# A change to a kernel

A Trainium2 kernel in raw Bass. Each change is traced through the code before it is run; then its result is given, and at the end why.

## The inputs

The reference program's inputs, by name, type and shape:

~~~text
x: float32 [64, 32, 256]
itok_B_1_198: int32 [64]
itok_B_0_6: int32 [64]
itok_Bx257_0_4111: int32 [64, 257]
itok_B_37_3939: int32 [64]
itok_B_0_3: int32 [64]
L0_cond_weights: float32 [200, 32, 32]
L0_ffn_W1: float32 [1024, 256]
L0_ffn_W2: float32 [256, 1024]
L0_ffn_W3: float32 [1024, 256]
L1_cond_W: float32 [256, 256]
L1_cond_A: float32 [8, 16, 256]
L1_cond_Bm: float32 [8, 256, 16]
L1_cond_scalings: float32 [8]
L1_ffn_gate: float32 [256, 32]
L1_ffn_gate_up_proj: float32 [32, 256, 192]
L1_ffn_down_proj: float32 [32, 96, 256]
L2_cond_Wq: float32 [256, 256]
L2_cond_Wk: float32 [128, 256]
L2_cond_Wv: float32 [128, 256]
L2_cond_Wo: float32 [256, 256]
L2_cond_q_norm_scale: float32 [32]
L2_cond_k_norm_scale: float32 [32]
L2_cond_k_blocks: float32 [4112, 4, 16, 32]
L2_cond_v_blocks: float32 [4112, 4, 16, 32]
L2_ffn_Wr: float32 [256, 1]
L2_ffn_br: float32 [1]
L2_ffn_W1: float32 [256, 1024]
L2_ffn_b1: float32 [1024]
L2_ffn_W2: float32 [1024, 256]
L2_ffn_b2: float32 [256]
L3_cond_W_base: float32 [256, 256]
L3_cond_Wt: float32 [256, 256]
L3_cond_A: float32 [4, 16, 256]
L3_cond_B_w: float32 [4, 256, 16]
L3_cond_Wp: float32 [256, 256]
L3_cond_scaling: float32 [4]
L3_ffn_gate_w: float32 [8, 256]
L3_ffn_w1: float32 [8, 352, 256]
L3_ffn_w2: float32 [8, 256, 176]
L3_ffn_shared_gate_up_w: float32 [1408, 256]
L3_ffn_shared_down_w: float32 [256, 704]
L3_ffn_shared_gate_w: float32 [1, 256]
~~~

## The kernel

This version passes the check below. Parts that the changes do not touch are left out, as marked.

~~~python
from contextlib import ExitStack
import numpy as np
import concourse.bass as bass
from concourse import mybir
ALU = mybir.AluOpType
ACT = mybir.ActivationFunctionType
F32 = mybir.dt.float32
BF16 = mybir.dt.bfloat16
FR = mybir.dt.float32r
I32 = mybir.dt.int32
X = mybir.AxisListType.X
P = 128
B, S, D = 64, 32, 256
T = B * S
KD = D // P
NT = T // P
CH = 512
NCH = T // CH
TPC = CH // P
BPT, BPC = P // S, CH // S
H0 = 1024
E1, K1, F1 = 32, 4, 96
E3, K3, F3, FS = 8, 2, 176, 704
R = 16
G, GS, HD = 4, 2, 32
BLOCK, WINDOW, NBLK, NROWS = 16, 128, 257, 4112
WB = WINDOW // BLOCK + S // BLOCK + 1
WK = WB * BLOCK
NEWB = S // BLOCK + 1
SEGS = NEWB * B
WG = 8
WGR = WG * WB
ROW = BLOCK * 2 * G * HD
KW = G * HD
SEL = 4
H2 = 1024
EPS = 1e-6
FAR = float(2 ** 17)
MASKED = -1e30
def pieces(total):
    return [min(P, total - a) for a in range(0, total, P)]
class Moe:
    def __init__(self, experts, chosen, shared, rank, total, step0, chunk0, acc0, piece0, split_down, high0):
        self.E, self.K, self.Z = experts, chosen, rank
        self.EW = experts + shared
        self.RW = self.EW + self.EW % 2
        self.shared = shared
        self.total = total
        self.widths = pieces(total)
        self.M = len(self.widths)
        self.step0, self.chunk0, self.acc0, self.piece0 = step0, chunk0, acc0, piece0
        self.split_down, self.high0 = split_down, high0
        self.links = 18 if shared else 16
M0 = H0 // P
SLOTS = 3
# ... lines 56 to 59 left out
TAIL_LINKS = 17
O_CREDIT = 16
MAGIC = 1.5 * 2 ** 23
TWO_PI_HI = 6.28125
TWO_PI_LO = float(2 * np.pi - 6.28125)
def constants():
# ... lines 66 to 72 left out
    seg_j, seg_b = np.repeat(np.arange(NEWB), B), np.tile(np.arange(B), NEWB)
    c = np.arange(WK)
    sel_t, sel_b = np.repeat(np.arange(TPC), BPT * SEL), np.tile(np.repeat(np.arange(BPT), SEL), TPC)
    def rows(x):
        return np.broadcast_to(np.asarray(x, np.float32).reshape(1, -1), (P, np.size(x)))
    late = {
# ... lines 79 to 87 left out
        "rank": rows(np.tile(np.arange(SEL), TPC * BPT)),
# ... lines 89 to 103 left out
    def sels(L, owner):
        x = np.zeros((P, L.M * P), np.float32)
        for j in range(3):
            x[j * L.EW + owner, np.arange(L.total)] = 1
        return x
# ... lines 109 to 115 left out
    def pack(d):
        at, out, o = {}, [], 0
        for name, x in d.items():
            x = np.asarray(x, np.float32).reshape(P, -1)
            at[name] = (o, x.shape[1])
            o += x.shape[1]
            out.append(x)
        return at, np.ascontiguousarray(np.concatenate(out, axis=1))
    return pack(late), pack(first), pack(cast)
class Chain:
    def __init__(self, eng, sem, base=0):
        self.eng, self.sem, self.base, self.n = eng, sem, base, 0
    def link(self, ins):
        self.n += 1
        ins.then_inc(self.sem, 1)
        self.eng.wait_ge(self.sem, self.base + self.n)
def build(nc, a):
    (late_at, _), (first_at, _), (cast_at, _) = constants()
    with ExitStack() as ctx:
        base = {}
        def sb(name, shape, dt=F32):
            base[name] = -(-nc.sbuf_base // 32) * 32
            return ctx.enter_context(nc.sbuf_tensor(name, shape, dt))
        def rounded(name, host, word, shape):
            assert word % 8 == 0
            return nc.alloc_sbuf_tensor_at(name, [P] + shape, FR, offset=base[host] + 4 * word).ap()
        def sem(name):
            return ctx.enter_context(nc.semaphore(name))
        ps = ctx.enter_context(nc.psum_tensor("ps", [P, 8, 512], F32))
        newblk = nc.dram_tensor("newblk", (SEGS, ROW), F32).ap()
        tab_d = nc.dram_tensor("tab_d", (B, WB), F32).ap()
        dest_d = nc.dram_tensor("dest_d", (B, NEWB * BLOCK), F32).ap()
        tok_d = nc.dram_tensor("tok_d", (B, S), I32).ap()
        xT = sb("xT", [P, KD, T])
        yT = sb("yT", [P, KD, T])
        qT = yT
        big = sb("big", [P, 2 * KD * N3 + L3.M * D])
        l1_gate = big[:, 0:KD * N1].rearrange("p (k n) -> p k n", k=KD)
# ... lines 154 to 156 left out
        l3_down = big[:, 2 * KD * N3:].rearrange("p (m n) -> p m n", n=D)
        stage = big[:, 0:2 * ROW].rearrange("p (j n) -> p j n", j=2)
        rest = big[:, 2 * ROW:]
        early = sb("early", [P, 12288])
        l0_w1 = early[:, 0:2048].rearrange("p (k n) -> p k n", k=KD)
        l0_w3 = early[:, 2048:4096].rearrange("p (k n) -> p k n", k=KD)
        l0_down = early[:, 4096:6144].rearrange("p (m n) -> p m n", n=D)
        w2mix = early[:, 6144:8192].rearrange("p (c n) -> p c n", n=D)
        xrows = early[:, 8192:12288].rearrange("p (i n) -> p i n", n=D)
        l1_down = early[:, 6144:12288].rearrange("p (m n) -> p m n", n=D)
        kvw = early[:, 0:ROW].rearrange("p (o n) -> p o n", o=BLOCK)
        halves = [early[:, ROW:2 * ROW], big[:, 2 * KD * N3:2 * KD * N3 + ROW]]
        kv2 = [x[:, j * (ROW // 2):(j + 1) * (ROW // 2)].rearrange("p (h b n) -> p h b n", h=2, b=BPT)
               for x in halves for j in range(2)]
        scr = early[:, 2 * ROW:3 * ROW]
        qkn = scr[:, 0:1536]
        sqr = scr[:, 1536:3072]
        kvrow = scr[:, 3072:4096].rearrange("p (t n) -> p t n", t=TPC)
        KTs = scr[:, 0:352].rearrange("p (s n) -> p s n", s=2)
        Pex = scr[:, 352:1056].rearrange("p (s h n) -> p s h n", s=2, h=2)
        Pn = scr[:, 1056:1760].rearrange("p (s h n) -> p s h n", s=2, h=2)
        PTs = scr[:, 1760:2784].rearrange("p (s h n) -> p s h n", s=2, h=2)
        Qbd = scr[:, 3072:4096].rearrange("p (s b n) -> p s b n", s=2, b=2)
        acol = scr[:, 2784:2800].rearrange("p (a s h) -> p a s h", a=4, s=2)
        mid = sb("mid", [P, 6144])
        F = {n: mid[:, 3072 + o:3072 + o + w] for n, (o, w) in first_at.items()}
        first_n = sum(w for _, w in first_at.values())
        assert 3072 + first_n <= 6144
        seen = mid[:, 0:3072]
        wqkv = mid[:, 0:1024].rearrange("p (k n) -> p k n", k=KD)
        wo = mid[:, 1024:1536].rearrange("p (g n) -> p g n", g=GS)
        w21 = mid[:, 1536:3584].rearrange("p (k n) -> p k n", k=KD)
        w22 = mid[:, 3584:5632].rearrange("p (m n) -> p m n", n=D)
# ... lines 190 to 201 left out
        C = {n: late[:, o:o + w] for n, (o, w) in late_at.items()}
        ident = C["ident"]
        identb = sb("identb", [P, P], BF16)
        tselb = sb("tselb", [P, BPT, P], BF16)
        selb = sb("selb", [P, L1.M * P], BF16)
        maskb = sb("maskb", [P, NT * WK], BF16)
        cosb = sb("cosb", [P, NT, HD // 2])
        sinb = sb("sinb", [P, NT, HD // 2])
        gain = sb("gain", [P, (G * GS + G) * HD])
        wr = sb("wr", [P, D])
        b21 = sb("b21", [P, H2 // P])
# ... lines 213 to 216 left out
        small3 = sb("small3", [P, KD, D + L3.RW])
        work = sb("work", [P, 2560])
        silu = work[:, 0:1536].rearrange("p (s n) -> p s n", s=SLOTS)
        hid = [work[:, 1536:2048], work[:, 2048:2560], mid[:, 4096:4608]]
        hidh = [rounded("hidh0", "work", 1536, [CH]), rounded("hidh1", "work", 2048, [CH]),
                rounded("hidh2", "mid", 4096, [CH])]
# ... lines 223 to 227 left out
        ycur = sb("ycur", [P, KD, CH])
# ... lines 229 to 253 left out
        kcol = sb("kcol", [P, 2, TPC * 12])
# ... lines 255 to 274 left out
        tok_i = sb("tok_i", [P, NT], I32)
        seg_i = sb("seg_i", [P, 2], I32)
        cur_i = sb("cur_i", [P, 3 * TPC], I32)
# ... lines 278 to 290 left out
        def split_matmul(out, weights, rows, start, stop):
            (wh, wl), (xh, xl) = weights, rows
            for n, (w, x) in enumerate(((wh, xh), (wh, xl), (wl, xh))):
                last = nc.tensor.matmul(out, w, x, start=start and n == 0,
                                        stop=stop and n == 2)
            return last
        def pe_gate_up(m, w, gate, up, ylow=ylow1):
            cols = slice(m * P, m * P + w)
            for bank, weights in ((m % 2, gate), (2 + m % 2, up)):
                for k in range(KD):
                    last = split_matmul(ps[0:w, bank, :], [x[:, cols] for x in weights[k]],
                                        (yhigh[:, k, :], ylow[:, k, :]), k == 0, k == KD - 1)
            last.then_inc(s["gu_ready"], 1)
        def pe_down(pe, m, w, down, split, step, last_m, high=hidh):
            pe.wait_ge(s["hid_ready"], step + m + 1)
            for d in range(KD):
                cols = slice(d * P, (d + 1) * P)
                if not split:
                    last = nc.tensor.matmul(ps[:, 6 + d, :], down[0:w, m, cols], hid[m % SLOTS][0:w, :],
                                            start=(m == 0), stop=(m == last_m))
                else:
                    last = split_matmul(ps[:, 6 + d, :], [x[0:w, m, cols] for x in down],
                                        (high[m % SLOTS][0:w, :], hidl[0:w, m % SLOTS, :]), m == 0, m == last_m)
            if m == last_m:
                last.then_inc(s["acc_ready"], 1)
        def act_high(act, m, w, step, high=hidh):
            act.wait_ge(s["hfull_ready"], step + m + 1)
            nc.scalar.activation(high[m % SLOTS][0:w, :], silu[0:w, m % SLOTS, :], ACT.Copy)\
                .then_inc(s["hhigh_ready"], 1)
        def dve_low(dve, m, w, step, high=hidh):
            dve.wait_ge(s["hhigh_ready"], step + m + 1)
            nc.vector.tensor_tensor(hidl[0:w, m % SLOTS, :], silu[0:w, m % SLOTS, :], high[m % SLOTS][0:w, :],
                                    ALU.subtract).then_inc(s["hid_ready"], 1)
        def act_silu(act, m, w, step):
            act.wait_ge(s["gu_ready"], step + m + 1)
            nc.scalar.activation(silu[0:w, m % SLOTS, :], ps[0:w, m % 2, :], ACT.Silu).then_inc(s["silu_ready"], 1)
        def dve_residual(dve, tc, acc0):
            dve.wait_ge(s["acc_ready"], tc + acc0 + 1)
            for d in range(KD):
                cols = xT[:, d, bass.ds(tc * CH, CH)]
                last = nc.vector.tensor_tensor(cols, ps[:, 6 + d, :], cols, ALU.add)
            last.then_inc(s["acc_used"], 1)
        def moe_pe(pe, L, tc, wbase, wa, wb, gate, up, down):
            step, n, piece = tc * L.M + L.step0, tc + L.chunk0, tc * L.M + L.piece0
# ... lines 335 to 355 left out
            def spread(m):
                w = L.widths[m]
                nc.tensor.matmul(ps[0:w, 4 + m % 2, :], selb[0:3 * L.EW, m * P:m * P + w], partsT[0:3 * L.EW, :],
                                 start=True, stop=True).then_inc(s["w_ready"], 1)
            high = hidh3 if L.shared else hidh
            for m in range(L.M):
# ... lines 362 to 364 left out
                if m == 1:
# ... lines 366 to 373 left out
                    spread(1)
                    pe.wait_ge(s["acc_used"], tc + L.acc0)
                if m >= 2:
                    if L.split_down:
# ... lines 378 to 384 left out
        def moe_act(act, L, tc):
            step, n = tc * L.M + L.step0, tc + L.chunk0
            act.wait_ge(s["y_ready"], n + 1)
            for d in range(KD):
                last = nc.scalar.activation(yhigh[:, d, :], ps[:, 2 + d, :], ACT.Copy)
            last.then_inc(s["ycur_ready"], 1)
            act.wait_ge(s["shifted"], n + 1)
            last = nc.scalar.activation(rt[1][:, 0:TPC * L.E], rt[0][:, 0:TPC * L.E], ACT.Exp)
            if L.shared:
                last = nc.scalar.activation(rcol[:, 3, :], rcol[:, 4, :], ACT.Exp, scale=-1.0)
            last.then_inc(s["exp_ready"], 1)
            act_silu(act, 0, L.widths[0], step)
            act_silu(act, 1, L.widths[1], step)
            act.wait_ge(s["partsT_ready"], n + 1)
            nc.scalar.activation(partsT[0:3 * L.EW, :], ps[:, 5, :].bitcast(BF16)[0:3 * L.EW, 0:CH],
                                 ACT.Copy).then_inc(s["partsT_used"], 1)
            for m in range(2, L.M):
                if L.split_down:
                    for h in range(0 if m == 2 else m - 1, m):
                        act_high(act, h, L.widths[h], tc * L.M + L.high0, hidh3)
                act_silu(act, m, L.widths[m], step)
            if L.split_down:
                act_high(act, L.M - 1, L.widths[-1], tc * L.M + L.high0, hidh3)
        def moe_dve(dve, L, li, tc, chain_sem):
# ... lines 409 to 421 left out
            E, EW = L.E, L.EW
            flat = TPC * E
            def tiles(x, e=E):
                return x[:, 0:TPC * e].rearrange("p (t e) -> p t e", t=TPC)
            def over(col, e=E):
                return col.broadcast_to([P, TPC, e])
# ... lines 428 to 430 left out
            nc.vector.sem_inc(s["passed"], 1)
# ... lines 432 to 478 left out
        rows16 = newblk.rearrange("s (o n) -> (s o) n", n=2 * KW)
        SC = 1.0 / 16.0
        block = ctx.enter_context(nc.Block())
        @block.sync
        def _(sp):
# ... lines 484 to 490 left out
            sp.dma_start(early[:, 0:4096], a["w13"]).then_inc(s["w0"], 16)
            sp.dma_start(xT[:, :, :], a["xT"]).then_inc(s["x"], 16)
            for dst, name in ((small1, "small1"), (b1s, "b1"), (small3, "small3"), (adapt_i, "adapt"),
                              (adapt_s, "adapt_s")):
# ... lines 495 to 511 left out
            with nc.allow_non_contiguous_dma(reason="2048 words"):
                sp.dma_start(tok_i[:, :], tok_d.rearrange("(i b) t -> (b t) i", b=BPT)).then_inc(s["tokld"], 16)
            sp.wait_ge(s["seggot"], 32)
            sp.dma_start(newblk[0:P, :], stage[:, 0, :]).then_inc(s["segst"], 16)
            sp.dma_start(newblk[P:SEGS, :], stage[0:B, 1, :]).then_inc(s["segst"], 16)
            sp.wait_ge(s["segst"], 32)
            sp.wait_ge(s["tokst"], 1)
            sp.dma_start(l1_gate, a["gate1"]).then_inc(s["big1"], 16)
            sp.dma_start(l1_up, a["up1"]).then_inc(s["big1"], 16)
            sp.wait_ge(s["acc_used"], NCH)
            sp.dma_start(l1_down, a["down1"]).then_inc(s["down1"], 16)
            sp.wait_ge(s["acc_used"], 2 * NCH)
            sp.dma_start(mid[:, 0:1024], a["l2w"][:, 0:1024]).then_inc(s["wqkv"], 16)
            k0 = first_at["key"][0]
            assert first_at["keyless"][0] == k0 + WK
            sp.dma_start(early[:, 7168:7168 + 2 * WK], a["first"][:, k0:k0 + 2 * WK]).then_inc(s["keys"], 16)
            sp.dma_start(mid[:, 1024:5632], a["l2w"][:, 1024:5632]).then_inc(s["l2w"], 16)
            sp.dma_start(big[:, 0:2 * KD * N3], a["gu3"]).then_inc(s["big3"], 16)
            with sp.Fori(0, NCH) as tc:
                for t in range(TPC):
                    slot = t % 2
                    sp.wait_ge(s["gnew0" if slot == 0 else "gnew1"], (tc * 2 + t // 2 + 1) * 16)
                    nc.sync.sem_inc(s["passed"], 1)
                    sp.wait_ge(s["o_ps"], tc * BPC + (O_CREDIT - BPC + BPT * (t + 1)))
                    for q in range(BPT):
                        for h, (i0, i1) in enumerate(((0, 6), (6, WB))):
                            sp.dma_start(kv2[t][0:(i1 - i0) * BLOCK, h, q, :],
                                         kvw[slot * 64 + q * WB + i0:slot * 64 + q * WB + i1, :, :])\
                                .then_inc(s["shuf0" if slot == 0 else "shuf1"], 16)
            sp.wait_ge(s["acc_used"], 3 * NCH)
            sp.dma_start(raw3, a["raw3"]).then_inc(s["raw3"], 16)
            sp.dma_start(l3_down, a["down3"]).then_inc(s["big3"], 16)
            with sp.Fori(0, NCH) as tc:
                sp.wait_ge(s["acc_used"], tc + 3 * NCH + 1)
                sp.dma_start(a["out"][:, :, bass.ds(tc * CH, CH)], xT[:, :, bass.ds(tc * CH, CH)])\
                    .then_inc(s["s_out"], 16)
            sp.wait_ge(s["s_out"], 16 * NCH)
        @block.gpsimd
        def _(pool):
            def gather(out, src, idx, signal, **kw):
                nc.gpsimd.indirect_dma_start(
                    out=out, out_offset=None, in_=src, in_offset=bass.IndirectOffsetOnAxis(ap=idx, axis=0), **kw
                ).then_inc(signal, 16)
            nc.gpsimd.memset(work[:, 0:2048], 0.0).then_inc(s["wzero"], 1)
            pool.wait_ge(s["condx"], 1)
            for i in range(NT):
                gather(wrows[:, i, :], a["cond_w"], cond_x[:, i:i + 1], s["wrows"])
            o1, o2 = cast_at["identb"][0], cast_at["sel1"][0]
            pool.dma_start(identb[:, :], a["cast"][:, o1:o1 + P]).then_inc(s["castb"], 16)
            pool.dma_start(tselb[:, :, :], a["cast"][:, o1 + P:o2].rearrange("p (q n) -> p q n", q=BPT))\
                .then_inc(s["castb"], 16)
            pool.dma_start(selb[:, :], a["cast"][:, o2:o2 + L1.M * P]).then_inc(s["castb"], 16)
            pool.wait_ge(s["condidx"], 1)
            gather(stage[:, 0, :], a["cache"], seg_i[:, 0:1], s["seggot"])
            gather(stage[0:B, 1, :], a["cache"], seg_i[0:B, 1:2], s["seggot"])
            pool.wait_ge(s["segst"], 32)
            pool.wait_ge(s["tokld"], 32)
            with pool.Fori(0, NCH) as tc:
                nc.gpsimd.tensor_copy(cur_i[:, 0:TPC], tok_i[:, bass.ds(tc * TPC, TPC)]).then_inc(s["curidx"], 1)
                pool.wait_ge(s["curidx"], tc + 1)
                pool.wait_ge(s["roped"], tc + 1)
                pool.wait_ge(s["v_ready"], tc + 1)
                nc.gpsimd.sem_inc(s["passed"], 1)
                for t in range(TPC):
                    nc.gpsimd.indirect_dma_start(
                        out=rows16, out_offset=bass.IndirectOffsetOnAxis(ap=cur_i[:, t:t + 1], axis=0),
                        in_=kvrow[:, t, :], in_offset=None, bounds_check=SEGS * BLOCK - 1, oob_is_err=False,
                    ).then_inc(s["scattered"], 16)
                pool.wait_ge(s["scattered"], (tc + 1) * (16 * TPC))
                nc.gpsimd.sem_inc(s["passed"], 1)
            pool.wait_ge(s["scattered"], 16 * NT)
            pool.wait_ge(s["masked"], 1)
            pool.wait_ge(s["qkv_end"], 1)
            nc.gpsimd.memset(Qbd, 0.0).then_inc(s["qzero"], 1)
            pool.wait_ge(s["qzero"], 1)
            o3 = cast_at["sel3"][0]
            pool.dma_start(selb[:, 0:L3.M * P], a["cast"][:, o3:o3 + L3.M * P]).then_inc(s["sel3"], 16)
            def old_blocks(t):
                slot = t % 2
                gather(early[slot * 64:slot * 64 + BPT * WB, 0:ROW], a["cache"], cur_i[0:BPT * WB, 4 + t:5 + t],
                       s["gold0" if slot == 0 else "gold1"])
            def new_blocks(tc, t):
                slot = t % 2
                pool.wait_ge(s["gold0" if slot == 0 else "gold1"], (tc * 2 + t // 2 + 1) * 16)
                nc.gpsimd.sem_inc(s["passed"], 1)
                gather(early[slot * 64:slot * 64 + BPT * WB, 0:ROW], newblk, cur_i[0:BPT * WB, 8 + t:9 + t],
                       s["gnew0" if slot == 0 else "gnew1"], bounds_check=SEGS - 1, oob_is_err=False)
            with pool.Fori(0, NCH) as tc:
                nc.gpsimd.tensor_copy(cur_i[0:BPT * WB, 4:8], win_i[:, bass.ds(tc * TPC, TPC)])
                nc.gpsimd.tensor_copy(cur_i[0:BPT * WB, 8:12], new_i[:, bass.ds(tc * TPC, TPC)])\
                    .then_inc(s["curidx2"], 1)
                pool.wait_ge(s["curidx2"], tc + 1)
                nc.gpsimd.sem_inc(s["passed"], 1)
                for t in range(TPC):
                    if t >= 2:
                        pool.wait_ge(s["shuf0" if t % 2 == 0 else "shuf1"], (tc * 2 + t // 2) * (16 * 2 * BPT))
                        nc.gpsimd.sem_inc(s["passed"], 1)
                    old_blocks(t)
                    if t >= 1:
                        new_blocks(tc, t - 1)
                new_blocks(tc, TPC - 1)
                pool.wait_ge(s["shuf0"], (tc * 2 + 2) * (16 * 2 * BPT))
                pool.wait_ge(s["shuf1"], (tc * 2 + 2) * (16 * 2 * BPT))
                nc.gpsimd.sem_inc(s["passed"], 1)
        @block.scalar
        def _(act):
# ... lines 618 to 620 left out
            for g in range(0, 8, 2):
                act.wait_ge(s["y0"], g + 1)
                nc.scalar.activation(yT[:, g % 2, (g // 2) * CH:(g // 2 + 1) * CH], ps[:, g, :], ACT.Copy)\
                    .then_inc(s["y0s"], 1)
            act.wait_ge(s["y0"], 8)
            act.wait_ge(s["w0"], 16)
            nc.scalar.activation(l0_high, early[:, 0:4096], ACT.Copy).then_inc(s["w0h"], 1)
            act.wait_ge(s["had"], 1)
            nc.scalar.activation(l0_down2[0], ps[:, 0:4, :].rearrange("p c (m n) -> p (c m) n", n=D), ACT.Copy).then_inc(s["down0"], 1)
            with act.Fori(0, NCH) as tc:
                act.wait_ge(s["gu_done"], tc + 1)
                nc.scalar.activation(yhigh, yT[:, :, bass.ds(tc * CH, CH)], ACT.Copy).then_inc(s["ycur_ready"], 1)
                for m in range(M0 + 1):
                    if m >= 1:
                        act_high(act, m - 1, P, tc * M0)
                    if m < M0:
                        act_silu(act, m, P, tc * M0)
            act.wait_ge(s["acc_used"], NCH)
            act.wait_ge(s["big1"], 32)
            act.wait_ge(s["tokst"], 1)
            for k in range(KD):
                nc.scalar.activation(l1_gateh[:, k, :], l1_gate[:, k, :], ACT.Copy).then_inc(s["w1h"], 1)
                nc.scalar.activation(l1_uph[k], l1_up[:, k, :], ACT.Copy).then_inc(s["w1h"], 1)
            with act.Fori(0, NCH) as tc:
                moe_act(act, L1, tc)
            with act.Fori(0, NCH) as tc:
                act.wait_ge(s["acc_used"], 2 * NCH)
                nc.scalar.activation(ycur[:, :, :], xT[:, :, bass.ds(tc * CH, CH)], ACT.Copy)\
                    .then_inc(s["xs_ready"], 1)
                act.wait_ge(s["qkv_ready"], tc + 1)
                nc.scalar.activation(sqr.rearrange("p (t n) -> p t n", t=TPC), ps[:, 0:4, 0:384], ACT.Square)\
                    .then_inc(s["squared"], 1)
                nc.scalar.activation(kvrow[:, :, KW:2 * KW], ps[:, 0:4, 384:512], ACT.Copy).then_inc(s["v_ready"], 1)
                act.wait_ge(s["ssq_ready"], tc + 1)
                nc.scalar.activation(kcol[:, 0, :], kcol[:, 1, :], ACT.Sqrt).then_inc(s["root_ready"], 1)
                act.wait_ge(s["qps_ready"], tc + 1)
                nc.scalar.activation(qT[:, :, bass.ds(tc * CH, CH)], ps[:, 4:6, :], ACT.Copy)\
                    .then_inc(s["qsb_ready"], 1)
                act.wait_ge(s["scattered"], (tc + 1) * (16 * TPC))
            act.wait_ge(s["qsb_ready"], NCH)
            nc.scalar.activation(rcol[:, 3, :], rcol[:, 1, :], ACT.Copy).then_inc(s["qkv_end"], 1)
            def keys_out(tc, n):
                act.wait_ge(s["kt_ps"], tc * BPC + (n + 1))
                nc.scalar.activation(KTs[:, n % 2, :], ps[:, n % 2, 0:WK], ACT.Copy).then_inc(s["kt_sb"], 1)
            def exponentials(tc, n):
                act.wait_ge(s["nb_ready"], tc * BPC + (n + 1))
                for h in range(2):
                    last = nc.scalar.activation(Pex[:, n % 2, h, :], ps[:, 2 + n % 2, h * WK:(h + 1) * WK], ACT.Exp,
                                                bias=acol[:, 1, n % 2, h:h + 1], scale=SC,
                                                accum_out=acol[:, 2, n % 2, h:h + 1])
                last.then_inc(s["p_ready"], 1)
            def probs_out(tc, n):
                act.wait_ge(s["pt_ps"], tc * BPC + (n + 1))
                nc.scalar.activation(PTs[0:96, n % 2, 0, :], ps[0:96, 4 + n % 2, 0:256], ACT.Copy)
                nc.scalar.activation(PTs[0:80, n % 2, 1, :], ps[0:80, 4 + n % 2, 256:512], ACT.Copy)\
                    .then_inc(s["pt_sb"], 1)
            with act.Fori(0, NCH) as tc:
                for n in range(BPC + 2):
                    if n < BPC:
# ... lines 680 to 684 left out
                act.wait_ge(s["ytok_ps"], tc + 1)
                nc.scalar.activation(ytok.rearrange("p (a b) n -> p a (b n)", a=2), ps[:, 0:2, :], ACT.Copy)\
                    .then_inc(s["ytok_sb"], 1)
                act.wait_ge(s["lex_ready"], tc + 1)
                nc.scalar.activation(lexe, lex, ACT.Exp).then_inc(s["lexe_ready"], 1)
                act.wait_ge(s["fx_ps"], tc + 1)
                nc.scalar.activation(fx, ps[:, 3, 0:128].rearrange("p (d n) -> p d n", d=KD), ACT.Copy)\
                    .then_inc(s["fx_sb"], 1)
                act.wait_ge(s["pwt_ps"], tc + 1)
                nc.scalar.activation(pwT[0:64, :], ps[0:64, 4, :], ACT.Copy).then_inc(s["pwt_sb"], 1)
                act.wait_ge(s["h_ps"], tc + 1)
                for m in range(H2 // P):
# ... lines 697 to 699 left out
                act.wait_ge(s["outl_ps"], tc + 1)
                nc.scalar.activation(outl[0:64, :], ps[0:64, 0, 0:256], ACT.Copy).then_inc(s["outl_sb"], 1)
            act.wait_ge(s["fin_ready"], 1)
            nc.scalar.activation(awt[:, :, :], ps[:, 0, 0:128].rearrange("p (k n) -> p k n", k=KD), ACT.Copy)
            nc.scalar.activation(wpb[:, :], ps[0:64, 1, 0:256], ACT.Copy).then_inc(s["fint_sb"], 1)
            act.wait_ge(s["acc_used"], 3 * NCH)
            act.wait_ge(s["big3"], 16)
            for k in range(KD):
                nc.scalar.activation(l3_gateh[:, k, :], l3_gate[:, k, :], ACT.Copy).then_inc(s["w3h"], 1)
                nc.scalar.activation(l3_uph[:, k, :], l3_up[:, k, :], ACT.Copy).then_inc(s["w3h"], 1)
            act.wait_ge(s["big3"], 32)
            nc.scalar.activation(l3_down2[0], l3_down, ACT.Copy).then_inc(s["w3h"], 1)
            with act.Fori(0, NCH) as tc:
                moe_act(act, L3, tc)
        @block.vector
        def _(dve):
# ... lines 716 to 788 left out
            def over_o(x):
                return x.unsqueeze(1).broadcast_to([P, BLOCK, B])
# ... lines 791 to 828 left out
            WR = BPT * WB
# ... lines 830 to 851 left out
            dve.wait_ge(s["x"], 16)
            with dve.Fori(0, NCH) as tc:
                dve.wait_ge(s["ycur_ready"], tc + 1)
                nc.vector.tensor_tensor(ylow1, yT[:, :, bass.ds(tc * CH, CH)], yhigh, ALU.subtract).then_inc(s["ylow_ready"], 1)
                for m in range(M0):
                    dve.wait_ge(s["silu_ready"], tc * M0 + (m + 1))
# ... lines 858 to 865 left out
            for k in range(KD):
# ... lines 867 to 870 left out
                nc.vector.tensor_tensor(l1_upl[:, k, :], l1_up[:, k, :], l1_uph[k],
                                        ALU.subtract).then_inc(s["w1l"], 1)
            with dve.Fori(0, NCH) as tc:
                moe_dve(dve, L1, 0, tc, s["stdlinks"])
                dve_residual(dve, tc, L1.acc0)
# ... lines 876 to 879 left out
            NH = G * GS + G
# ... lines 881 to 883 left out
            ch.link(nc.vector.tensor_scalar(hi, off0, float(WINDOW), None, ALU.add))
            ch.link(nc.vector.tensor_tensor(least, hi, kv, ALU.subtract))
            def per_tile(x):
                return x[:, 0:NT].unsqueeze(2).broadcast_to([P, NT, WK])
            def per_key(x):
                return x.unsqueeze(1).broadcast_to([P, NT, WK])
            ma = early[:, 0:NT * WK].rearrange("p (i c) -> p i c", i=NT)
            mb = early[:, ROW:ROW + NT * WK].rearrange("p (i c) -> p i c", i=NT)
            ch.link(nc.vector.tensor_tensor(ma, per_key(keyless), per_tile(off0), ALU.is_gt))
            ch.link(nc.vector.tensor_tensor(mb, per_key(keyless), per_tile(hi), ALU.is_le))
            ch.link(nc.vector.tensor_tensor(ma, ma, mb, ALU.mult))
            ch.link(nc.vector.tensor_tensor(mb, per_key(keynum), per_tile(least), ALU.is_ge))
            ch.link(nc.vector.tensor_tensor(ma, ma, mb, ALU.mult))
            nc.vector.tensor_scalar(maskb[:, :], early[:, 0:NT * WK], -MASKED, MASKED, ALU.mult, ALU.add)\
                .then_inc(s["masked"], 1)
            with dve.Fori(0, NCH) as tc:
                ch = Chain(dve, s["qklinks"], tc * 7)
                dve.wait_ge(s["squared"], tc + 1)
                ch.link(nc.vector.tensor_reduce(kcol[:, 0, :], sqr.rearrange("p (h d) -> p h d", d=HD), X, ALU.add))
                nc.vector.tensor_scalar(kcol[:, 1, :], kcol[:, 0, :], 1.0 / HD, EPS, ALU.mult, ALU.add)\
                    .then_inc(s["ssq_ready"], 1)
                dve.wait_ge(s["root_ready"], tc + 1)
                ch.link(nc.vector.reciprocal(kcol[:, 1, :], kcol[:, 0, :]))
                qk4 = qkn.rearrange("p (t h d) -> p t h d", t=TPC, d=HD)
                for t in range(TPC):
                    last = nc.vector.tensor_tensor(
                        qk4[:, t, :, :], ps[:, t, 0:384].rearrange("p (h d) -> p h d", d=HD),
                        kcol[:, 1, t * NH:(t + 1) * NH].unsqueeze(2).broadcast_to([P, NH, HD]), ALU.mult)
                ch.link(last)
                qk3 = qkn.rearrange("p (t n) -> p t n", t=TPC)
                ch.link(nc.vector.tensor_tensor(qk3, qk3, gain[:, :].unsqueeze(1).broadcast_to([P, TPC, NH * HD]),
                                                ALU.mult))
                def trig(table):
                    return table[:, bass.ds(tc * TPC, TPC), :].unsqueeze(2).broadcast_to([P, TPC, NH, HD // 2])
                def temp(x):
                    return x.rearrange("p (t h d) -> p t h d", t=TPC, d=HD // 2)
                low, high = qk4[:, :, :, 0:HD // 2], qk4[:, :, :, HD // 2:HD]
                tmp = [temp(sqr[:, 0:768]), temp(sqr[:, 768:1536]), temp(work[:, 0:768]), temp(work[:, 1024:1792])]
                nc.vector.tensor_tensor(tmp[0], low, trig(cosb), ALU.mult)
                nc.vector.tensor_tensor(tmp[1], high, trig(sinb), ALU.mult)
                nc.vector.tensor_tensor(tmp[2], high, trig(cosb), ALU.mult)
                ch.link(nc.vector.tensor_tensor(tmp[3], low, trig(sinb), ALU.mult))
                k4 = kvrow[:, :, 0:KW].rearrange("p t (g d) -> p t g d", g=G)
                nq = G * GS
                nc.vector.tensor_tensor(low[:, :, 0:nq, :], tmp[0][:, :, 0:nq, :], tmp[1][:, :, 0:nq, :], ALU.subtract)
                nc.vector.tensor_tensor(high[:, :, 0:nq, :], tmp[2][:, :, 0:nq, :], tmp[3][:, :, 0:nq, :], ALU.add)
                ch.link(nc.vector.tensor_tensor(k4[:, :, :, 0:HD // 2], tmp[0][:, :, nq:, :], tmp[1][:, :, nq:, :],
                                                ALU.subtract))
                ch.link(nc.vector.tensor_tensor(k4[:, :, :, HD // 2:], tmp[2][:, :, nq:, :], tmp[3][:, :, nq:, :],
                                                ALU.add))
                nc.vector.tensor_copy(kcol[:, 0, 0:1], kcol[:, 1, 0:1]).then_inc(s["roped"], 1)
                assert ch.n == 7
            def block_diagonals(tc, n):
                if n >= 4:
                    dve.wait_ge(s["s_ps"], tc * BPC + (n - 2))
                q = Qbd[:, (n // 2) % 2, :, :].rearrange("p b (g h t) -> p b g h t", g=G, h=GS)
                for g in range(G):
                    rows = slice(g * HD, (g + 1) * HD)
                    src = qT[rows, :, bass.ds(tc * CH + n * S, 2 * S)].rearrange("p h (b t) -> p b h t", b=2)
                    last = nc.vector.tensor_copy(q[rows, :, g, :, :], src)
                last.then_inc(s["qbd_ready"], 2)
            def normalise(tc, n):
                dve.wait_ge(s["rr_ready"], tc * BPC + (n + 1))
                for h in range(2):
                    last = nc.vector.tensor_scalar(Pn[:, n % 2, h, :], Pex[:, n % 2, h, :],
                                                   acol[:, 3, n % 2, h:h + 1], None, ALU.mult)
                last.then_inc(s["pn_ready"], 1)
            def maxima(tc, n):
                dve.wait_ge(s["s_ps"], tc * BPC + (n + 1))
                nc.vector.tensor_reduce(acol[:, 0, n % 2, :],
                                        ps[:, 2 + n % 2, 0:2 * WK].rearrange("p (h c) -> p h c", h=2), X, ALU.max)\
                    .then_inc(s["mlinks"], 1)
                dve.wait_ge(s["mlinks"], tc * BPC + (n + 1))
                nc.vector.tensor_scalar(acol[:, 1, n % 2, :], acol[:, 0, n % 2, :], -SC, None, ALU.mult)\
                    .then_inc(s["nb_ready"], 1)
            def sums(tc, n):
                dve.wait_ge(s["p_ready"], tc * BPC + (n + 1))
                nc.vector.reciprocal(acol[:, 3, n % 2, :], acol[:, 2, n % 2, :]).then_inc(s["rr_ready"], 1)
            def values_out(tc, n):
                dve.wait_ge(s["o_ps"], tc * BPC + (O_CREDIT + n + 1))
                nc.vector.tensor_copy(oT[:, :, n * S:(n + 1) * S],
                                      ps[:, 6 + n % 2, 0:GS * S].rearrange("p (h t) -> p h t", h=GS))\
                    .then_inc(s["o_sb"], 1)
            dve.wait_ge(s["qzero"], 1)
            with dve.Fori(0, NCH) as tc:
                block_diagonals(tc, 0)
                for n in range(1, BPC + 3):
# ... lines 971 to 976 left out
                    if n <= BPC:
                        sums(tc, n - 1)
                        normalise(tc, n - 1)
                ch = Chain(dve, s["chain2"], tc * TAIL_LINKS)
                dve.wait_ge(s["ytok_sb"], tc + 1)
                ch.link(nc.vector.tensor_tensor(ywr, ytok, wr[:, :].unsqueeze(1).broadcast_to([P, TPC, D]), ALU.mult))
                ch.link(nc.vector.tensor_reduce(lcol[:, 0, :], ywr, X, ALU.add))
                ch.link(nc.vector.tensor_scalar(lcol[:, 1, :], lcol[:, 0, :], br[:, 0:1], None, ALU.add))
                def r3(x):
                    return x[:, 0:P].rearrange("p (t e) -> p t e", t=TPC)
                def const(x):
                    return x.unsqueeze(1).broadcast_to([P, TPC, S])
                def over(x, n=S):
                    return x.unsqueeze(2).broadcast_to([P, TPC, n])
# ... lines 991 to 993 left out
                nc.vector.sem_inc(s["passed"], 1)
# ... lines 995 to 1005 left out
                ch.link(nc.vector.tensor_tensor(r3(rt[4]), r3(rt[3]), const(C["before"]), ALU.mult))
                ch.link(nc.vector.tensor_tensor(r3(rt[3]), r3(rt[4]), r3(rt[2]), ALU.add))
                ch.link(nc.vector.tensor_reduce(lcol[:, 3, :], r3(rt[3]), X, ALU.add))
                NP = TPC * BPT * SEL
# ... lines 1010 to 1037 left out
        def _(pe):
            nc.tensor.sem_inc(s["o_ps"], O_CREDIT)
            pe.wait_ge(s["rowps"], 1)
            nc.tensor.matmul(ps[:, 7, 0:256], C["ones"][0:B, :], diag4[0:B, :, :], start=True, stop=True)\
# ... lines 1042 to 1057 left out
            pe.wait_ge(s["w0l"], 2)
            nc.tensor.sem_inc(s["gu_done"], 1)
            with pe.Fori(0, NCH) as tc:
                pe.wait_ge(s["ylow_ready"], tc + 1)
                for m in range(M0):
# ... lines 1063 to 1065 left out
                    if m == M0 - 1:
                        nc.tensor.sem_inc(s["gu_done"], 1)
                    if m >= 2:
                        pe_down(pe, m - 2, P, l0_down2, True, tc * M0, M0 - 1)
                for m in (M0 - 2, M0 - 1):
                    pe_down(pe, m, P, l0_down2, True, tc * M0, M0 - 1)
                pe.wait_ge(s["acc_used"], tc + 1)
            pe.wait_ge(s["small1"], 80)
            pe.wait_ge(s["castb"], 48)
            pe.wait_ge(s["down1"], 16)
            pe.wait_ge(s["w1l"], 1 + 2 * KD)
            with pe.Fori(0, NCH) as tc:
                moe_pe(pe, L1, tc, small1[:, :, 0:D], small1[:, :, D:D + P], b1s,
                       [(l1_gateh[:, k, :], l1_gatel[:, k, :]) for k in range(KD)],
                       [(l1_uph[k], l1_upl[:, k, :]) for k in range(KD)], l1_down)
            pe.wait_ge(s["wqkv"], 16)
            with pe.Fori(0, NCH) as tc:
                pe.wait_ge(s["xs_ready"], tc + 1)
                for t in range(TPC):
                    for k in range(KD):
                        last = nc.tensor.matmul(ps[:, t, :], ycur[:, k, t * P:(t + 1) * P], wqkv[:, k, :],
                                                start=(k == 0), stop=(k == KD - 1))
                last.then_inc(s["qkv_ready"], 1)
                pe.wait_ge(s["roped"], tc + 1)
                pe.wait_ge(s["v_ready"], tc + 1)
                for t in range(TPC):
                    for h in range(GS):
                        last = nc.tensor.transpose(ps[:, 4 + h, t * P:(t + 1) * P],
                                                   qkn.rearrange("p (t n) -> p t n", t=TPC)[:, t, h * P:(h + 1) * P],
                                                   ident)
                last.then_inc(s["qps_ready"], 1)
            pe.wait_ge(s["qsb_ready"], NCH)
            pe.wait_ge(s["l2w"], 16)
            pe.wait_ge(s["masked"], 1)
            def keys(tc, n):
                t, q = n // BPT, n % BPT
                if q == 0:
                    pe.wait_ge(s["shuf0" if t % 2 == 0 else "shuf1"], (tc * 2 + t // 2 + 1) * (16 * 2 * BPT))
                nc.tensor.transpose(ps[:, n % 2, 0:96], kv2[t][0:96, 0, q, 0:KW], ident[0:96, 0:96])
                nc.tensor.transpose(ps[:, n % 2, 96:WK], kv2[t][0:80, 1, q, 0:KW], ident[0:80, 0:80])\
                    .then_inc(s["kt_ps"], 1)
            def scores(tc, n):
                pe.wait_ge(s["kt_sb"], tc * BPC + (n + 1))
                pe.wait_ge(s["qbd_ready"], tc * BPC + (n + 1))
                for h in range(2):
                    out = ps[:, 2 + n % 2, h * WK:(h + 1) * WK]
                    nc.tensor.matmul(out, Qbd[:, (n // 2) % 2, n % 2, h * P:(h + 1) * P], KTs[:, n % 2, :], start=True, stop=False)
                    last = nc.tensor.matmul(out, tselb[:, n % BPT, :],
                                            maskb[:, bass.ds(tc * (TPC * WK) + (n // BPT) * WK, WK)],
                                            start=False, stop=True)
                last.then_inc(s["s_ps"], 1)
            def probs(tc, n):
                pe.wait_ge(s["pn_ready"], tc * BPC + (n + 1))
                bank = ps[:, 4 + n % 2, :]
                for h in range(2):
                    nc.tensor.transpose(bank[0:96, h * P:(h + 1) * P], Pn[:, n % 2, h, 0:96], ident)
                for h in range(2):
                    last = nc.tensor.transpose(bank[0:80, 256 + h * P:256 + (h + 1) * P], Pn[:, n % 2, h, 96:WK],
                                               ident)
                last.then_inc(s["pt_ps"], 1)
            def values(tc, n):
                t, q = n // BPT, n % BPT
                pe.wait_ge(s["pt_sb"], tc * BPC + (n + 1))
                if n >= 2:
                    pe.wait_ge(s["o_sb"], tc * BPC + (n - 1))
                for g in range(G):
                    for h, r in ((0, 96), (1, 80)):
                        last = nc.tensor.matmul(ps[g * HD:(g + 1) * HD, 6 + n % 2, 0:GS * S],
                                                kv2[t][0:r, h, q, KW + g * HD:KW + (g + 1) * HD],
                                                PTs[0:r, n % 2, h, g * GS * S:(g + 1) * GS * S],
                                                start=(h == 0), stop=(h == 1))
                last.then_inc(s["o_ps"], 1)
            with pe.Fori(0, NCH) as tc:
# ... lines 1139 to 1162 left out
                NP = TPC * BPT * SEL
# ... lines 1164 to 1187 left out
                last.then_inc(s["acc_ready"], 1)
                pe.wait_ge(s["acc_used"], tc + 2 * NCH + 1)
            pe.wait_ge(s["raw3"], 16)
            aT, wt, bn, wpT = raw3[:, :, 0:64], raw3[:, :, 64:320], raw3[:, :, 320:384], raw3[:, :, 384:640]
# ... lines 1192 to 1206 left out
def kernel(**inputs):
# ... lines 1208 to 1212 left out
    def fold(w):
        return w.reshape(KD, P, -1).transpose(1, 0, 2)
    def tokens(x):
        return _np.repeat(x, S).reshape(NT, P).T
# ... lines 1217 to 1226 left out
    scal3 = _np.tile(_np.repeat(v["L3_cond_scaling"], R), 2)
# ... lines 1228 to 1230 left out
    arrays = {
        "cond": tokens(v["itok_B_1_198"]),
        "kv": _np.concatenate([tokens(kvlen), _np.tile(kvlen, 2)[:, None]], axis=1),
# ... lines 1234 to 1266 left out
    arrays["gain"] = _np.broadcast_to(_np.concatenate([_np.tile(arrays.pop("gq"), G * GS),
                                                       _np.tile(arrays.pop("gk"), G)])[None], (P, 384))
    nc = _bacc.Bacc("TRN2", target_bir_lowering=False, num_devices=1)
    sent, a = {}, {}
    for name, x in arrays.items():
        x = _np.ascontiguousarray(x)
        sent[f"in_{name}"] = x
        a[name] = nc.dram_tensor(f"in_{name}", x.shape, _mybir.dt.from_np(x.dtype), kind="ExternalInput").ap()
    a["out"] = nc.dram_tensor("out_x", (P, KD, T), _mybir.dt.float32, kind="ExternalOutput").ap()
# ... lines 1276 to 1280 left out
~~~

## The check

Each version is built for the chip and then run in the instruction-level simulator with its race detector on. The run must end, and the outputs must be finite and agree with the reference within bounds. A version can fail by a data race, a semaphore race, a deadlock, NaN or inf, wrong values, a read of memory that it has not written, or a refusal by the build. The simulator fills memory that was never written with NaN and refuses most reads of bytes that still belong to an earlier tile.

## Change 1, to the kernel above

~~~diff
--- before.py
+++ after.py
@@ -169,9 +169,10 @@
         kv2 = [x[:, j * (ROW // 2):(j + 1) * (ROW // 2)].rearrange("p (h b n) -> p h b n", h=2, b=BPT)
                for x in halves for j in range(2)]
         scr = early[:, 2 * ROW:3 * ROW]
-        qkn = scr[:, 0:1536]
-        sqr = scr[:, 1536:3072]
-        kvrow = scr[:, 3072:4096].rearrange("p (t n) -> p t n", t=TPC)
+        qkvs = [scr, halves[1]]
+        qkn = [x[:, 0:1536] for x in qkvs]
+        sqr = [x[:, 1536:3072] for x in qkvs]
+        kvrow = [x[:, 3072:4096].rearrange("p (t n) -> p t n", t=TPC) for x in qkvs]
         KTs = scr[:, 0:352].rearrange("p (s n) -> p s n", s=2)
         Pex = scr[:, 352:1056].rearrange("p (s h n) -> p s h n", s=2, h=2)
         Pn = scr[:, 1056:1760].rearrange("p (s h n) -> p s h n", s=2, h=2)
@@ -566,19 +567,16 @@
             gather(stage[0:B, 1, :], a["cache"], seg_i[0:B, 1:2], s["seggot"])
             pool.wait_ge(s["segst"], 32)
             pool.wait_ge(s["tokld"], 32)
-            with pool.Fori(0, NCH) as tc:
-                nc.gpsimd.tensor_copy(cur_i[:, 0:TPC], tok_i[:, bass.ds(tc * TPC, TPC)]).then_inc(s["curidx"], 1)
-                pool.wait_ge(s["curidx"], tc + 1)
-                pool.wait_ge(s["roped"], tc + 1)
-                pool.wait_ge(s["v_ready"], tc + 1)
-                nc.gpsimd.sem_inc(s["passed"], 1)
+            for c in range(NCH):
+                pool.wait_ge(s["roped"], c + 1)
+                pool.wait_ge(s["v_ready"], c + 1)
                 for t in range(TPC):
+                    i = c * TPC + t
                     nc.gpsimd.indirect_dma_start(
-                        out=rows16, out_offset=bass.IndirectOffsetOnAxis(ap=cur_i[:, t:t + 1], axis=0),
-                        in_=kvrow[:, t, :], in_offset=None, bounds_check=SEGS * BLOCK - 1, oob_is_err=False,
+                        out=rows16, out_offset=bass.IndirectOffsetOnAxis(ap=tok_i[:, i:i + 1], axis=0),
+                        in_=kvrow[c % 2][:, t, :], in_offset=None, bounds_check=SEGS * BLOCK - 1, oob_is_err=False,
                     ).then_inc(s["scattered"], 16)
-                pool.wait_ge(s["scattered"], (tc + 1) * (16 * TPC))
-                nc.gpsimd.sem_inc(s["passed"], 1)
+                pool.wait_ge(s["scattered"], (c + 1) * (16 * TPC))
             pool.wait_ge(s["scattered"], 16 * NT)
             pool.wait_ge(s["masked"], 1)
             pool.wait_ge(s["qkv_end"], 1)
@@ -643,20 +641,30 @@
                 nc.scalar.activation(l1_uph[k], l1_up[:, k, :], ACT.Copy).then_inc(s["w1h"], 1)
             with act.Fori(0, NCH) as tc:
                 moe_act(act, L1, tc)
-            with act.Fori(0, NCH) as tc:
-                act.wait_ge(s["acc_used"], 2 * NCH)
-                nc.scalar.activation(ycur[:, :, :], xT[:, :, bass.ds(tc * CH, CH)], ACT.Copy)\
-                    .then_inc(s["xs_ready"], 1)
-                act.wait_ge(s["qkv_ready"], tc + 1)
-                nc.scalar.activation(sqr.rearrange("p (t n) -> p t n", t=TPC), ps[:, 0:4, 0:384], ACT.Square)\
+            def rows_in(c):
+                nc.scalar.activation(ycur[:, :, :], xT[:, :, c * CH:(c + 1) * CH], ACT.Copy).then_inc(s["xs_ready"], 1)
+            def queries_out(c):
+                act.wait_ge(s["qps_ready"], c + 1)
+                nc.scalar.activation(qT[:, :, c * CH:(c + 1) * CH], ps[:, 4:6, :], ACT.Copy)\
+                    .then_inc(s["qsb_ready"], 1)
+            act.wait_ge(s["acc_used"], 2 * NCH)
+            act.wait_ge(s["masked"], 1)
+            rows_in(0)
+            for c in range(NCH):
+                act.wait_ge(s["qkv_ready"], c + 1)
+                nc.scalar.activation(sqr[c % 2].rearrange("p (t n) -> p t n", t=TPC), ps[:, 0:4, 0:384], ACT.Square)\
                     .then_inc(s["squared"], 1)
-                nc.scalar.activation(kvrow[:, :, KW:2 * KW], ps[:, 0:4, 384:512], ACT.Copy).then_inc(s["v_ready"], 1)
-                act.wait_ge(s["ssq_ready"], tc + 1)
+                if c >= 2:
+                    act.wait_ge(s["scattered"], (c - 1) * (16 * TPC))
+                nc.scalar.activation(kvrow[c % 2][:, :, KW:2 * KW], ps[:, 0:4, 384:512], ACT.Copy)\
+                    .then_inc(s["v_ready"], 1)
+                if c + 1 < NCH:
+                    rows_in(c + 1)
+                if c >= 1:
+                    queries_out(c - 1)
+                act.wait_ge(s["ssq_ready"], c + 1)
                 nc.scalar.activation(kcol[:, 0, :], kcol[:, 1, :], ACT.Sqrt).then_inc(s["root_ready"], 1)
-                act.wait_ge(s["qps_ready"], tc + 1)
-                nc.scalar.activation(qT[:, :, bass.ds(tc * CH, CH)], ps[:, 4:6, :], ACT.Copy)\
-                    .then_inc(s["qsb_ready"], 1)
-                act.wait_ge(s["scattered"], (tc + 1) * (16 * TPC))
+            queries_out(NCH - 1)
             act.wait_ge(s["qsb_ready"], NCH)
             nc.scalar.activation(rcol[:, 3, :], rcol[:, 1, :], ACT.Copy).then_inc(s["qkv_end"], 1)
             def keys_out(tc, n):
@@ -896,34 +904,36 @@
             ch.link(nc.vector.tensor_tensor(ma, ma, mb, ALU.mult))
             nc.vector.tensor_scalar(maskb[:, :], early[:, 0:NT * WK], -MASKED, MASKED, ALU.mult, ALU.add)\
                 .then_inc(s["masked"], 1)
-            with dve.Fori(0, NCH) as tc:
-                ch = Chain(dve, s["qklinks"], tc * 7)
-                dve.wait_ge(s["squared"], tc + 1)
-                ch.link(nc.vector.tensor_reduce(kcol[:, 0, :], sqr.rearrange("p (h d) -> p h d", d=HD), X, ALU.add))
+            for c in range(NCH):
+                ch = Chain(dve, s["qklinks"], c * 7)
+                dve.wait_ge(s["squared"], c + 1)
+                ch.link(nc.vector.tensor_reduce(kcol[:, 0, :], sqr[c % 2].rearrange("p (h d) -> p h d", d=HD), X, ALU.add))
                 nc.vector.tensor_scalar(kcol[:, 1, :], kcol[:, 0, :], 1.0 / HD, EPS, ALU.mult, ALU.add)\
                     .then_inc(s["ssq_ready"], 1)
-                dve.wait_ge(s["root_ready"], tc + 1)
+                dve.wait_ge(s["root_ready"], c + 1)
                 ch.link(nc.vector.reciprocal(kcol[:, 1, :], kcol[:, 0, :]))
-                qk4 = qkn.rearrange("p (t h d) -> p t h d", t=TPC, d=HD)
+                dve.wait_ge(s["v_ready"], c + 1)
+                qk4 = qkn[c % 2].rearrange("p (t h d) -> p t h d", t=TPC, d=HD)
                 for t in range(TPC):
                     last = nc.vector.tensor_tensor(
                         qk4[:, t, :, :], ps[:, t, 0:384].rearrange("p (h d) -> p h d", d=HD),
                         kcol[:, 1, t * NH:(t + 1) * NH].unsqueeze(2).broadcast_to([P, NH, HD]), ALU.mult)
+                nc.vector.sem_inc(s["normed"], 1)
                 ch.link(last)
-                qk3 = qkn.rearrange("p (t n) -> p t n", t=TPC)
+                qk3 = qkn[c % 2].rearrange("p (t n) -> p t n", t=TPC)
                 ch.link(nc.vector.tensor_tensor(qk3, qk3, gain[:, :].unsqueeze(1).broadcast_to([P, TPC, NH * HD]),
                                                 ALU.mult))
                 def trig(table):
-                    return table[:, bass.ds(tc * TPC, TPC), :].unsqueeze(2).broadcast_to([P, TPC, NH, HD // 2])
+                    return table[:, c * TPC:(c + 1) * TPC, :].unsqueeze(2).broadcast_to([P, TPC, NH, HD // 2])
                 def temp(x):
                     return x.rearrange("p (t h d) -> p t h d", t=TPC, d=HD // 2)
                 low, high = qk4[:, :, :, 0:HD // 2], qk4[:, :, :, HD // 2:HD]
-                tmp = [temp(sqr[:, 0:768]), temp(sqr[:, 768:1536]), temp(work[:, 0:768]), temp(work[:, 1024:1792])]
+                tmp = [temp(work[:, j * 768:(j + 1) * 768]) for j in range(3)] + [temp(sqr[c % 2][:, 0:768])]
                 nc.vector.tensor_tensor(tmp[0], low, trig(cosb), ALU.mult)
                 nc.vector.tensor_tensor(tmp[1], high, trig(sinb), ALU.mult)
                 nc.vector.tensor_tensor(tmp[2], high, trig(cosb), ALU.mult)
                 ch.link(nc.vector.tensor_tensor(tmp[3], low, trig(sinb), ALU.mult))
-                k4 = kvrow[:, :, 0:KW].rearrange("p t (g d) -> p t g d", g=G)
+                k4 = kvrow[c % 2][:, :, 0:KW].rearrange("p t (g d) -> p t g d", g=G)
                 nq = G * GS
                 nc.vector.tensor_tensor(low[:, :, 0:nq, :], tmp[0][:, :, 0:nq, :], tmp[1][:, :, 0:nq, :], ALU.subtract)
                 nc.vector.tensor_tensor(high[:, :, 0:nq, :], tmp[2][:, :, 0:nq, :], tmp[3][:, :, 0:nq, :], ALU.add)
@@ -1079,21 +1089,28 @@
                        [(l1_gateh[:, k, :], l1_gatel[:, k, :]) for k in range(KD)],
                        [(l1_uph[k], l1_upl[:, k, :]) for k in range(KD)], l1_down)
             pe.wait_ge(s["wqkv"], 16)
-            with pe.Fori(0, NCH) as tc:
-                pe.wait_ge(s["xs_ready"], tc + 1)
+            def projections(c):
+                pe.wait_ge(s["xs_ready"], c + 1)
+                if c >= 1:
+                    pe.wait_ge(s["normed"], c)
                 for t in range(TPC):
                     for k in range(KD):
                         last = nc.tensor.matmul(ps[:, t, :], ycur[:, k, t * P:(t + 1) * P], wqkv[:, k, :],
                                                 start=(k == 0), stop=(k == KD - 1))
                 last.then_inc(s["qkv_ready"], 1)
-                pe.wait_ge(s["roped"], tc + 1)
-                pe.wait_ge(s["v_ready"], tc + 1)
+            def queries(c):
+                pe.wait_ge(s["roped"], c + 1)
                 for t in range(TPC):
                     for h in range(GS):
-                        last = nc.tensor.transpose(ps[:, 4 + h, t * P:(t + 1) * P],
-                                                   qkn.rearrange("p (t n) -> p t n", t=TPC)[:, t, h * P:(h + 1) * P],
-                                                   ident)
+                        last = nc.tensor.transpose(
+                            ps[:, 4 + h, t * P:(t + 1) * P],
+                            qkn[c % 2].rearrange("p (t n) -> p t n", t=TPC)[:, t, h * P:(h + 1) * P], ident)
                 last.then_inc(s["qps_ready"], 1)
+            projections(0)
+            for c in range(NCH):
+                if c + 1 < NCH:
+                    projections(c + 1)
+                queries(c)
             pe.wait_ge(s["qsb_ready"], NCH)
             pe.wait_ge(s["l2w"], 16)
             pe.wait_ge(s["masked"], 1)
~~~

### Trace

1. The diff, hunk by hunk.
 - Views: `qkn`, `sqr` and `kvrow` become pairs over `scr` and `halves[1]`.
 - Pool: the loop is unrolled. The scatter index is `tok_i[:, i:i+1]`, the `cur_i` copy and `curidx` go, and the source is `kvrow[c % 2]`.
 - ACT: the loop is unrolled with `rows_in` and `queries_out`. There is a new wait on `masked`, and the `scattered` wait moves to `(c - 1) * 64` for c >= 2.
 - DVE: the loop is unrolled with a new wait on `v_ready`. `nc.vector.sem_inc(s["normed"], 1)` is new, and the temporaries are `work[0:2304]` plus `sqr[c % 2][:, 0:768]`.
 - PE: `projections(c+1)` is issued before `queries(c)`, with a new wait on `normed`. The `v_ready` wait is gone. Banks 0-3 and 4-5 are touched.

2. Does `halves[1]` hold live data? With E3=8, F3=176, FS=704, the width is 8*176+704 = 2112, so `2 * KD * N3` is 8448 if N3 is that width, and `halves[1]` is words 8448 to 12544 of `big`. The `gu3` load writes `big[:, 0:2*KD*N3]`, which is disjoint. The layer 1 up weights are consumed before `acc_used` reaches 2*NCH, and ACT waits for that before `rows_in(0)`. The later writer is the sync engine's `kv2[2]` and `kv2[3]` DMA. It waits on `gnew0`/`gnew1`, whose gathers follow the Pool's `qkv_end` wait, and `qkv_end` follows `qsb_ready` = 4. Closed by `act.wait_ge(s["qsb_ready"], NCH)` and, for the scatters that read `kvrow[1]`, by Pool's own `scattered` waits before those gathers.

3. Could the mask temporaries meet the early `sqr` write? `ma` is early words 0 to 2816, `mb` is 4096 to 6912, and the keys sit at 7168 to 7520. `scr` starts at 8192, so none overlap. The new `masked` wait also holds ACT back. The mask chain needs `keys`, which the sync engine sends after `acc_used` 2*NCH, and nothing printed in it needs ACT's new loop. No cycle appears there.

4. Pool indices. `tok_i` is int32 [P, 16], and column i = c*4+t runs 0 to 15. It is loaded before `pool.wait_ge(s["tokld"], 32)`, and no printed line writes it afterwards. The old copy gave the same columns. `scattered` reaches 64, 128, 192 and 256, and Pool waits for each total before the next chunk is issued. ACT's wait of 64 at c=2 can therefore only be met by chunk 0, and 128 at c=3 only by chunks 0 and 1. No mixture of increments is possible.

5. Reuse of `kvrow[c % 2]`. At c=2 ACT waits for 64 before writing the V half. DVE writes the K half only after `dve.wait_ge(s["v_ready"], c + 1)`, which is 3, incremented after that scatter wait. Both halves are closed.

6. Reuse of `qkn[c % 2]`. DVE at c=2 overwrites chunk 0's queries after `root_ready` 3. ACT issues that Sqrt after `queries_out(1)`, which waited `qps_ready` 2, so PE's transposes of chunks 0 and 1 are complete. `queries(c)` waits `roped`, incremented after all writes of `qkn`. The V rows are not read by PE, so dropping its `v_ready` wait there loses nothing for the transposes.

7. Reuse of `sqr` and `work`. `tmp[3]` covers `sqr[c%2][0:768]` after the reduction has been linked. The next Square there is at c+2, after `qkv_ready` c+3, whose projections needed `normed` c+2, hence DVE past chunk c's links. `work[0:2304]` includes `hid` words, but layer 1 is finished. The temporaries' last readers in each chunk precede the final link.

8. Banks 4-5: `queries(1)` waits `roped` 2, behind `root_ready` 2. ACT issued that Sqrt after `queries_out(0)`, and the Trainium skill's PSUM page gives the ACT queue as strict FIFO. `ycur`: `rows_in(c+1)` follows the `qkv_ready` c+1 wait, so the projections have finished reading it.

9. Is there a deadlock? Projections 0 gives `qkv_ready` 1. ACT squares, copies V, fills `ycur` for chunk 1, then waits `ssq_ready` 1. DVE supplies it, gets `root_ready` 1, and increments `normed` to 1. PE runs projections 1, then queries 0 on `roped` 1. ACT at c=1 takes `qps_ready` 1 in `queries_out(0)`, then Sqrt. PE's projections 2 wait `normed` 2, which follows. At c=3 PE issues only `queries(3)`, and ACT closes with `queries_out(3)`. No cycle.

10. Banks 0-3 are single, so projections(c+1) must follow all readers of chunk c. ACT's readers, Square and the V copy, are covered: DVE waited `squared` and `v_ready` before `normed`. These waits also keep DVE's normalising reads off ACT's reads in the same banks.

11. What of DVE's own reads? The order is four `tensor_tensor` instructions reading `ps[:, t, 0:384]`, then `nc.vector.sem_inc(s["normed"], 1)`, and only then `ch.link(last)`. `link` attaches the `qklinks` increment to the fourth instruction and issues the wait. In the instruction stream `sem_inc` stands between the last PSUM read and the wait for it. The preceding wait is `v_ready`, before any of the four reads.

12. Does `sem_inc` wait for the reads? The Trainium skill, "PSUM — Partial Sum Buffer", says semaphore operations are sequencer instructions. The sequencer waits only until prior instructions are dispatched, and such an increment is not a completion signal. With c=0, `normed` can become 1 while the read of bank 3, or earlier ones, is in flight. DVE's FIFO queue orders the reads among themselves, not against this increment.

13. Is there another edge to PE? `projections(1)` waits `xs_ready` 2, given by ACT's `rows_in(1)` before `root_ready` 1, and `normed` 1. `roped` 1 is waited for only in `queries(0)`, which now comes after `projections(1)`. The completion count `qklinks` is not waited for by PE. So `nc.tensor.matmul(ps[:, 0, :], ...)` of chunk 1 is unordered with DVE reading `ps[:, 0..3, 0:384]` of chunk 0. The old loop had this edge through `roped`. The same gap recurs for projections 2 and 3.

14. Other `sem_inc` uses. The DMA `passed` increments carry no buffer hand-over in the printed lines. The `gu_done` one does guard `yhigh`, but ACT's own `act_silu` at the last m already waited `gu_ready`, so that case does not lean on it. `normed` has no such second edge. Its declaration is among lines left out and is not guessed at.

15. Weighing. Storage, scatter counts and loop progress close. The one open place is the increment of `normed` ahead of the wait on the PSUM reads, leaving a write by PE against a read by DVE in banks 0-3 unordered. Values may well come out right in timing, but a race detector should report it at the first overlap, projections(1). The remaining doubt is whether the simulator treats the increment as following completion. The forecast is a data race.

Verdict before the run: it fails with a data race (chance of passing: 22 in 100).

### Result

The version failed with a data race.

~~~text
PsumBankConflict: PSUM bank conflict (core 0): PE WRITE(ps) and the earlier DVE READ(ps) both use PSUM bank 0, partitions 0-31, and nothing orders them: the earlier instruction is DVE instruction #483 and engine PE is only synchronized with DVE instructions through #482.
Prior Instruction I-1643 : DVE TensorTensor wait:S[v_ready]>=1 out=[dt.float32@early_set+8192:[[12288, 128], [1, 384]]] in=[dt.float32@ps_set:[[4096, 128], [1, 384]], dt.float32@kcol_set+48:[[96, 128], [1, 12], [0, 32]]] op=AluOpType.mult 
Current Instruction I-3524 :  PE Matmult wait:S[normed]>=1 out=[dt.float32@ps_set:[[4096, 128], [1, 512]]] in=[dt.float32@mid_set:[[6144, 128], [1, 512]], dt.float32@ycur_set:[[1024, 128], [1, 128]]] start_tensor_calc=True stop_tensor_calc=False tile_size=(128, 128) tile_position=(0, 0) 
~~~

## Trying a fix

Steps 11 to 13 found it: DVE #483 is chunk 0's first read of `ps`, bank 0; PE, behind `normed` >= 1, knows DVE only through #482. The increment must follow the wait in `ch.link(last)`. Likewise, the next chunk's reduction lost its order after the `roped` copy into `kcol[:, 0, 0:1]`.

~~~diff
--- before.py
+++ after.py
@@ -908,4 +908,6 @@
                 ch = Chain(dve, s["qklinks"], c * 7)
                 dve.wait_ge(s["squared"], c + 1)
+                if c >= 1:
+                    dve.wait_ge(s["roped"], c)
                 ch.link(nc.vector.tensor_reduce(kcol[:, 0, :], sqr[c % 2].rearrange("p (h d) -> p h d", d=HD), X, ALU.add))
                 nc.vector.tensor_scalar(kcol[:, 1, :], kcol[:, 0, :], 1.0 / HD, EPS, ALU.mult, ALU.add)\
@@ -919,6 +921,6 @@
                         qk4[:, t, :, :], ps[:, t, 0:384].rearrange("p (h d) -> p h d", d=HD),
                         kcol[:, 1, t * NH:(t + 1) * NH].unsqueeze(2).broadcast_to([P, NH, HD]), ALU.mult)
+                ch.link(last)
                 nc.vector.sem_inc(s["normed"], 1)
-                ch.link(last)
                 qk3 = qkn[c % 2].rearrange("p (t n) -> p t n", t=TPC)
                 ch.link(nc.vector.tensor_tensor(qk3, qk3, gain[:, :].unsqueeze(1).broadcast_to([P, TPC, NH * HD]),
~~~

`link` waits for the fourth read, which completes after the other three, so `normed` then orders all readers of banks 0-3 before the next projections. `qklinks` still counts 7 per chunk. The added `roped` wait uses DVE's own earlier increment, so it cannot form a cycle, and it orders two writes of `kcol`. A second fault may sit in the left-out lines or in the new home of the second buffers, but the printed reuses all close. Chance of passing: 85 in 100.

The patched version passed the check.

The run confirms that with `sem_inc` after `ch.link(last)` the check finds no fault; the patched version was not run on a chip. The swap cures the fault and keeps the change's pipelining. It gives up only the early release of banks 0-3 while their reads run. The `roped` wait holds each later chunk's reduction behind the previous copy; no run tested it alone, so its need is not proven.

## Why change 1 failed

The deciding rule is on the Trainium skill's PSUM page: a sequencer-only increment can fire while prior engine work is in flight. Before the change PE waited for `roped` in the same pass, before the next chunk's matmuls, and that protected the reads. By that page a real overlap on one bank and quadrant raises `PSUM_COLLISION` and mostly gives wrong reads, so the result on a chip could be wrong as well; that was not run.

The trace in hindsight. The forecast of a data race was right, and steps 11 to 13 decided it.

One side step is false. Step 7 says "The temporaries' last readers in each chunk precede the final link". The K-high `tensor_tensor`, which reads `tmp[2]` and `tmp[3]`, is itself the seventh and final link. The wait on that link still covers it.

Step 2 rested on `N3`, which is left out, and said so with "if". Step 15's doubt, whether the simulator treats the increment as completion, is settled: it does not. The trace did not look at the `roped` copy and the next reduction, which both write `kcol[:, 0, 0:1]`. The patched version waits there, so its pass does not show whether that order was needed. The pass supports the trace's closures on storage and scatter in the checker only.

To carry over. When a change lets one engine refill a buffer earlier, check that what it waits for is ordered after the completion of every other engine's last read of the buffer. The increment may sit on that read itself, on a later instruction of the engine that completes after it, on a drain, or on a `sem_inc` issued after a wait for the read. A bare `sem_inc` with no such wait and no drain before it does not show that the read is done.
